# A change to a kernel

A Trainium2 kernel in raw Bass. Each change is traced through the code before it is run; then its result is given, and at the end why.

## The kernel

This version passes the check below. Parts that the changes do not touch are left out, as marked.

~~~python
from contextlib import ExitStack
import numpy as np
import concourse.bass as bass
from concourse import mybir
F32 = mybir.dt.float32
BF16 = mybir.dt.bfloat16
I32 = mybir.dt.int32
U32 = mybir.dt.uint32
ALU = mybir.AluOpType
ACT = mybir.ActivationFunctionType
AX = mybir.AxisListType
P = 128
HEADS = 16
HEAD_DIM = 16
# ... lines 15 to 18 left out
GROUP = 4
TERMS = [(0, 0), (0, 1), (0, 2), (1, 0), (1, 1), (2, 0)]
# ... lines 21 to 24 left out
    def __init__(self, c):
        self.c = c
        self.parity = c % 2
        self.home = c % 4
    def plus(self, n):
        return Seq(self.c + n)
class Signal:
    def __init__(self, sem, per, primed=0):
        self.sem, self.per, self.primed = sem, per, primed
    def due(self, s, n):
        return s.c * self.per + n > 0
    def at(self, s, n):
        value = s.c * self.per + n + self.primed
        assert value > 0, "nothing to wait for, or prime it"
        return value
def tower(nc, x, weight, w_qk, w_v, w_o, w_gate, w_exp, rope, ident, identb, mask, tables, out):
    B, S, _ = out.shape
    DEPTH, D = weight.shape
    C = D // P
    T = S // P
    E = w_gate.shape[2]
    G = HEADS // GROUP
    CAP = P + B * S
# ... lines 48 to 54 stand in the diff
        n = min(GROUP, 512 // ((i + 1) * P))
        U1 += [(i, h, n) for h in range(0, GROUP, n)]
    for j in range(T):
        n = min(GROUP, 512 // ((T - j) * P))
        U2 += [(j, h, n) for h in range(0, GROUP, n)]
    N1, N2 = len(U1), len(U2)
    A1, A2 = N1 * G, N2 * G
    RING = 8
    assert N1 == N2 == 11 and E <= HEADS and C * D <= W
    LEAD = N1 + 7
    S1B, S2B, PVB, MB = 0, 3, 5, 6
    XB, YB = (0, 1), (2, 3, 4)
    with ExitStack() as ctx:
        def sb(name, shape, dt=F32):
            return ctx.enter_context(nc.sbuf_tensor(name, shape, dt))
        def signal(name, per, primed=0):
            return Signal(ctx.enter_context(nc.semaphore(name)), per, primed)
        wqk = sb("wqk", [P, C, 4, P])
        wv = sb("wv", [P, C, HEADS * VD])
        wo = sb("wo", [P, C, D + E])
        wg = sb("wg", [P, C, E])
        we = sb("we", [P, C, E, D])
        trig = sb("trig", [P, 2, S])
# ... lines 78 to 81 left out
        before = sb("before", [P, 2, P], BF16)
        cnt = sb("cnt", [P, E])
        pad = sb("pad", [P, W // 4])
        tok = sb("tok", [P, T])
        tab = sb("tab", [1, E + 64 + E * E + 2 * NT])
        ids_all = sb("ids_all", [P, B, T], I32)
        ids = sb("ids", [P, T], I32)
        emb = [sb(f"emb{p}", [P, T, D]) for p in range(4)]
# ... lines 90 to 94 left out
        xn = sb("xn", [P, T, D])
        xnT = sb("xnT", [P, C, S])
        turn = sb("turn", [P, 2, 2, S])
        qk = sb("qk", [P, 2, 2, S])
        parts = sb("parts", [P, 3, 2, 2, S], BF16)
        stacks = [[sb(f"{t}s{p}", [P, HEADS, S], BF16) for p in range(2)] for t in "qk"]
        qs, ks = ([half[0:TROWS + MROWS, :, :] for half in pair] for pair in stacks)
        VN = T * HEADS * 2 * HEAD_DIM
        vbuf = sb("vbuf", [P, 2 * VN])
        vaug = [vbuf[:, p * VN:(p + 1) * VN].rearrange("p (i h d) -> p i h d", i=T, h=HEADS)
                for p in range(2)]
        negm = sb("negm", [P, 2, GROUP, T])
        mrest = sb("mrest", [P, 2, GROUP, T])
        mparts = sb("mparts", [P, 2, MROWS, GROUP, T], BF16)
        mrow = sb("mrow", [MROWS * T * GROUP, 2, P], BF16)
        probs = sb("probs", [P, RING, 512])
        oT = sb("oT", [P, 2, S])
        rden = sb("rden", [P, 2, T * GROUP])
        attn = sb("attn", [P, T, D])
        bT = sb("bT", [P, C, S])
        logit = sb("logit", [P, T, E])
        gate = sb("gate", [P, 2, T, E])
        gmax = sb("gmax", [P, 2, T])
        xr = sb("xr", [P, T, W])
        xn2 = xr[:, :, 0:D]
        h2 = xr[:, :, D:2 * D]
        wo_rows = xr[:, 0, 0:C * D].rearrange("p (c k) -> p c k", c=C)
        onehot = sb("onehot", [P, T, E], BF16)
        slot = sb("slot", [P, 2, T, E])
        pos = sb("pos", [P, 2, T])
        done = sb("done", [1, E])
        shift = sb("shift", [1, E + 1])
        tiles = sb("tiles", [1, 2, NT], I32)
# ... lines 128 to 134 stand in the diff
        NORM_STEPS = 2 * T + 2 + 3 * 3 + 1
        ids_in = signal("ids_in", 0)
        consts = signal("front_consts", 0)
        consts2 = signal("later_consts", 0)
        experts_in = signal("experts_in", 0)
        s_init = signal("init", 0)
        ids_cp = signal("ids_copied", 1)
        emb_zero = signal("emb_zero", 1)
        rows_in = signal("rows_in", 16 * T)
        n_step = [signal("front_norm_step", NORM_STEPS), signal("back_norm_step", NORM_STEPS, 1)]
        xn_rdy = signal("xn_ready", T)
        xt_ps = signal("xT_in_psum", C)
        xt_rdy = signal("xT_ready", C)
        qk_ps = signal("qk_in_psum", 4)
        v_ps = signal("v_in_psum", 2)
        v_rdy = signal("v_ready", 2)
        turned = signal("rope_products", 8)
        roped = signal("rope_sums", 4)
        high = signal("high_parts", 2)
        less = signal("rests", 2)
        middle = signal("middle_parts", 2)
        low = signal("low_parts", 2)
        stacked = [signal(f"stacked_half{x}", 16 * 4 * len(TERMS)) for x in range(2)]
        s1_ps = signal("scores_in_psum", A1)
        s1_max = signal("maxima", A1)
        m_step = signal("maxima_split_step", 3 * G)
        m_rdy = signal("maxima_split", G)
        mt_ps = signal("maxT_in_psum", G)
        mt_rdy = signal("maxT_ready", G)
        m_in = [signal(f"max_rows_in{p}", 16 * G // 2) for p in range(2)]
# ... lines 165 to 168 left out
        ot_rdy = signal("oT_ready", G)
        o_ps = signal("o_in_psum", G)
        rd_rdy = signal("denominators", G)
        at_rdy = signal("attn_ready", G)
# ... lines 173 to 181 left out
        centred = signal("gate_weights_centred", 0)
        wog_ps = signal("gate_columns_in_psum", 0)
        wog_rdy = signal("gate_columns_ready", 0)
        lg_ps = signal("last_logits_in_psum", 0)
        lg_rdy = signal("logits_ready", T)
        g_step = signal("gate_step", 5)
        we_rdy = signal("experts_with_identity", 0)
        r_ps = signal("ranks_in_psum", 1)
        r_step = signal("route_step", 6, 1)
        p_rdy = signal("positions_ready", 1)
        routed = signal("rows_routed", 16 * T)
        xr_free = signal("routed_rows_free", 1, 1)
        pad_set = signal("pad_set", 0)
        padded = signal("pads_written", 0)
        ta_step = signal("first_tiles_step", 0)
        tb_step = signal("later_tiles_step", 0)
        tile_in = [signal(f"tile{u}_in", 16) for u in range(RT)]
        xi_ps = signal("tileT_in_psum", 0)
        xi_rdy = signal("tileT_ready", 0)
        y_ps = signal("y_in_psum", 0)
        y_rdy = signal("y_ready", 0)
        y_out = [signal(f"y{u}_scattered", 16) for u in range(RT)]
        waited = signal("waited", 0)
# ... lines 205 to 211 stand in the diff
        out_rows = out.rearrange("b s d -> (b s) d")
        def schedule(engine, before_first, body, after_last):
            before_first(Seq(-1))
            for c in range(B):
                body(Seq(c), c == 0, c == B - 1)
            after_last(Seq(B - 1))
        def p_unit(k, u):
            j, _, n = u
            w = (T - j) * P
            return probs[:, k % RING, 0:n * w].rearrange("p (h w) -> p h w", w=w)
        def stack(engine, f, half, part, t, only=slice(None)):
            part_rdy = (high, middle, low)[part]
            engine.wait_ge(part_rdy.sem, part_rdy.at(f, t + 1))
            dst = (qs, ks)[t][f.parity]
            heads = slice(half * HEADS // 2, (half + 1) * HEADS // 2)
            rows = [(2 * n + eo, eo) for n, term in enumerate(TERMS) if term[t] == part for eo in range(2)]
            for r, eo in rows[only]:
                engine.dma_start(dst[r:TROWS:TROWS // PAIRS, heads, :],
                                 parts[half * P // 2:(half + 1) * P // 2, part, t, eo, :])\
                    .then_inc(stacked[half].sem, 16)
        def misc(m):
            return MB + m % 2
        M0, M1 = MB, MB + 1
        @block.sync
        def _(sp):
            sp.dma_start(ids_all[:, :, :], x).then_inc(ids_in.sem, 16)
            for dst, src in ((idf, ident), (wqk, w_qk), (trig, rope), (wv, w_v)):
                sp.dma_start(dst[:], src).then_inc(consts.sem, 16)
            for dst, src in ((idb, identb), (causal, mask[0]), (rank, mask[1]),
                             (before, tables[0]), (cnt, tables[1]), (tok, tables[2]), (tab, tables[3]), (wg, w_gate)):
                sp.dma_start(dst[:], src).then_inc(consts2.sem, 16)
            for p in range(2):
                sp.dma_start(ks[p][TROWS:TROWS + MROWS, :, :], tables[4]).then_inc(consts2.sem, 16)
            def max_rows(s, g):
                sp.wait_ge(mt_rdy.sem, mt_rdy.at(s, g + 1))
                sp.dma_start(qs[s.parity][TROWS:TROWS + MROWS, g * GROUP:(g + 1) * GROUP, :]
                             .rearrange("a h (i n) -> a (h i) n", n=P),
                             mrow[:, g % 2, :]).then_inc(m_in[g % 2].sem, 16)
            def start(s):
                f = s.plus(1)
                sp.dma_start(wo[:, :, 0:D], w_o[0]).then_inc(consts2.sem, 16)
                stack(sp, f, 0, 0, 0, slice(4, 6))
                stack(sp, f, 0, 0, 1)
                stack(sp, f, 0, 1, 0)
                stack(sp, f, 0, 2, 1)
                for part in range(3):
                    stack(sp, f, 1, part, 0)
                max_rows(f, 0)
                sp.dma_start(wo_rows, w_o[1]).then_inc(wo_rows_in.sem, 16)
                sp.dma_start(we[:], w_exp).then_inc(experts_in.sem, 16)
            def pads(a, b):
                for e in range(a, b):
                    sp.dma_start(routed_rows[e * CAP:e * CAP + P, :].rearrange("p (a w) -> p a w", a=4),
                                 pad[:, :].unsqueeze(1).to_broadcast([P, 4, W // 4])).then_inc(padded.sem, 16)
            def body(s, first, last):
                f, b = s.plus(1), s.plus(-1)
                max_rows(s, 1)
                if last:
                    sp.wait_ge(pad_set.sem, 1)
                    pads(0, E // 2)
                if not last:
                    if s2_ps.due(s, 0):
                        sp.wait_ge(s2_ps.sem, s2_ps.at(s, 0))
                    stack(sp, f, 0, 0, 0)
                    stack(sp, f, 0, 1, 0)
                    stack(sp, f, 0, 0, 1)
                max_rows(s, 2)
                if last:
                    pads(E // 2, E + 1)
                if not last:
                    stack(sp, f, 0, 2, 0)
                    stack(sp, f, 0, 1, 1)
                    stack(sp, f, 0, 2, 1)
                    stack(sp, f, 1, 0, 0)
                max_rows(s, 3)
                if not last:
                    for part, t in ((1, 0), (2, 0), (0, 1), (1, 1), (2, 1)):
                        stack(sp, f, 1, part, t)
                    max_rows(f, 0)
                if not first:
                    sp.wait_ge(routed.sem, routed.at(b, 16 * T))
                    sp.sem_inc(xr_free.sem, 1)
            def load(n):
                u = n % RT
                row = sp.value_load(tiles[0:1, 0, n:n + 1], min_val=0, max_val=E * CAP)
                if n >= RT:
                    sp.wait_ge(y_out[u].sem, n // RT * 16)
                sp.dma_start(xin[u], routed_rows[bass.ds(row, P), :]).then_inc(tile_in[u].sem, 16)
            def end(s):
                sp.wait_ge(ta_step.sem, N_TA)
                for n in range(NA):
                    load(n)
                sp.wait_ge(routed.sem, B * routed.per)
                sp.wait_ge(padded.sem, 16 * (E + 1))
                sp.wait_ge(tb_step.sem, N_TB)
                for n in range(NA, NT):
                    load(n)
                for u in range(RT):
                    sp.wait_ge(y_out[u].sem, len(range(u, NT, RT)) * 16)
            schedule(sp, start, body, end)
        @block.gpsimd
        def _(pool):
            pool.sem_inc(xr_free.sem, xr_free.primed)
            zero = pool.to_reg(0.0)
            pool.wait_ge(ids_in.sem, 16)
            def gather_start(n):
                if rows_in.due(n, 0):
                    pool.wait_ge(rows_in.sem, rows_in.at(n, 0))
                if n.c >= 4:
                    pool.wait_ge(h2_rdy.sem, h2_rdy.at(n.plus(-4), 2))
                pool.sem_inc(waited.sem, 1)
                nc.gpsimd.tensor_copy(ids[:, :], ids_all[:, n.c, :]).then_inc(ids_cp.sem, 1)
                nc.gpsimd.memset(emb[n.home][:, :, :], 0.0).then_inc(emb_zero.sem, 1)
# ... lines 325 to 327 left out
            def gather(n, i):
                nc.gpsimd.indirect_dma_start(
                    out=emb[n.home][:, i, :], out_offset=None, in_=weight,
# ... lines 331 to 372 left out
            def body(s, first, last):
                f, b, n = s.plus(1), s.plus(-1), s.plus(2)
                for t in range(A2):
                    mask_unit(s, t // N2, t % N2)
                    if not last:
                        if t == 24 and n.c + 1 < B:
                            gather_start(n.plus(1))
                        if 25 <= t < 25 + T and n.c + 1 < B:
# ... lines 381 to 399 left out
            def scatter(n):
                u = n % RT
                pool.wait_ge(y_rdy.sem, n + 1)
                pool.sem_inc(waited.sem, 1)
                nc.gpsimd.indirect_dma_start(
                    out=out_rows, in_=y[u], in_offset=None,
                    out_offset=bass.IndirectOffsetOnAxis(ap=xin[u][:, 2 * D:2 * D + 1].bitcast(U32), axis=0),
                    bounds_check=B * S - 1, oob_is_err=False).then_inc(y_out[u].sem, 16)
            def end(s):
                for n in range(ROUTED_AFTER):
# ... lines 410 to 412 left out
                for n in range(ROUTED_AFTER, NT):
# ... lines 414 to 416 left out
        def _(act):
# ... lines 418 to 424 left out
            def v_half(s, k, bank=MB):
# ... lines 426 to 431 left out
                copy(vaug[f.parity][:, 2 * k:2 * k + 2, :, 0:VD],
                     ps[:, bank:bank + 2, 0:HEADS * VD].rearrange("p i (h d) -> p i h d", d=VD), v_rdy)
# ... lines 434 to 458 left out
            def out_T(s, g):
                act.wait_ge(pv_done.sem, pv_done.at(s, (g + 1) * N2))
                if o_ps.due(s, g - 1):
                    act.wait_ge(o_ps.sem, o_ps.at(s, g - 1))
                copy(oT[:, g % 2, :], ps[:, PVB, :], ot_rdy)
# ... lines 464 to 468 left out
            def front_apply(n, i):
                if xt_ps.due(n, 0):
                    act.wait_ge(xt_ps.sem, xt_ps.at(n, 0))
                apply_norm(0, n, emb[n.home], xn, xn_rdy, i)
            def attn_T(s, c):
# ... lines 474 to 477 left out
                copy(bT[:, c, :], ps[:, misc(6 + c), :], aT_rdy)
            def start(s):
# ... lines 480 to 493 left out
                    stack(act, f, 1, part, 1)
                max_row(f, 0, misc(19))
                xT(n, 0)
                xT(n, 1)
            def body(s, first, last):
                f, n = s.plus(1), s.plus(2)
                for t in range(A2):
                    g, k = t // N2, t % N2
                    exp_unit(s, g, k)
                    if k == 3 and not (first and g == 0):
                        out_T(s if g else s.plus(-1), (g - 1) % G)
                    if t in (6, 17, 27 if last else 28):
                        max_row(s, g + 1, (M1, M0, M1 if last else M0)[g])
                    if not last:
                        if t == 7:
                            high_part(f, 0)
                        if t == 11:
                            middle_part(f, 0)
                        if t == 14:
                            high_part(f, 1)
                        if t == 18:
                            middle_part(f, 1)
                        if t in (26, 31):
# ... lines 517 to 532 stand in the diff
            def tile_T(n):
                act.wait_ge(xi_ps.sem, n + 1)
                if n > 1:
                    act.wait_ge(y_ps.sem, n - 1)
# ... lines 537 to 547 stand in the diff
        def _(dve):
            nc.vector.memset(pad[:, :], 1.0).then_inc(pad_set.sem, 1)
            for p in range(2):
                nc.vector.memset(vaug[p], 1.0).then_inc(s_init.sem, 1)
            for sig in (n_step[1], r_step, h2_rdy):
                dve.sem_inc(sig.sem, sig.primed)
            def norm(which, s, src, dst, ready, piece):
                step, st, agg, v = n_step[which], stats[:, which], mv[:, which], nv[:, which]
                done = [0, 1, 2, 3, 4, 8, 9, 10, 13, 16, 19, 20][piece]
                root = v[:, 2, :] if which else rs[:, s.home, :]
                def link(ins):
                    ins.then_inc(step.sem, 1)
                if piece < T:
                    link(nc.vector.bn_stats(st[:, piece, :], src[:, piece, :]))
                elif piece == 4:
                    dve.wait_ge(step.sem, step.at(s, done))
                    if ready.due(s, 0):
                        dve.wait_ge(ready.sem, ready.at(s, 0))
                    dve.sem_inc(waited.sem, 1)
                    for i in range(T):
                        link(nc.vector.bn_aggr(agg[:, i, :], st[:, i, :]))
                elif piece == 5:
                    dve.wait_ge(step.sem, step.at(s, done))
                    link(nc.vector.tensor_scalar(v[:, 0, :], agg[:, :, 1], EPS, None, ALU.add))
                elif piece == 6:
# ... lines 573 to 575 left out
                elif piece < 10:
# ... lines 577 to 582 left out
                    link(nc.vector.scalar_tensor_tensor(out=root if piece == 9 else v[:, 2, :],
                                                        in0=v[:, 3, :], scalar=1.5,
                                                        in1=v[:, 2, :], op0=ALU.add, op1=ALU.mult))
                elif piece == 10:
# ... lines 587 to 589 left out
                else:
                    assert done == step.per
# ... lines 592 to 595 left out
            def front_norm(f, piece):
                if piece == 0:
                    dve.wait_ge(rows_in.sem, rows_in.at(f, 16 * T))
                if piece == 11:
                    if xt_ps.due(f, 0):
                        dve.wait_ge(xt_ps.sem, xt_ps.at(f, 0))
                norm(0, f, emb[f.home], xn, xn_rdy, piece)
            def back_norm(k, piece):
                if piece < T:
                    dve.wait_ge(h2_rdy.sem, h2_rdy.at(k, piece // 2 + 1))
                norm(1, k, h2, xn2, xn2_rdy, piece)
# ... lines 607 to 633 left out
            def divide(s, g, bank):
# ... lines 635 to 643 left out
                nc.vector.tensor_tensor(
# ... lines 645 to 647 left out
                    ALU.mult).then_inc(at_rdy.sem, 1)
# ... lines 649 to 652 left out
            def residual(s, half):
# ... lines 654 to 658 left out
                nc.vector.tensor_tensor(h2[:, 2 * half:2 * half + 2, :], emb[k.home][:, 2 * half:2 * half + 2, :],
                                        ps[:, MB:MB + 2, 0:D], ALU.add).then_inc(h2_rdy.sem, 1)
            def last_residual(k, half):
                dve.wait_ge(wo_ps.sem, wo_ps.at(k, half + 1))
                dve.wait_ge(xr_free.sem, xr_free.at(k, 0))
                nc.vector.tensor_tensor(h2[:, 2 * half:2 * half + 2, :], emb[k.home][:, 2 * half:2 * half + 2, :],
                                        ps[:, MB + half, :].rearrange("p (i d) -> p i d", i=2),
                                        ALU.add).then_inc(h2_rdy.sem, 1)
            def last_logits(k):
                dve.wait_ge(lg_ps.sem, 1)
                for i in range(T):
                    logits(k, i, ps[:, PVB, i * E:(i + 1) * E])
# ... lines 671 to 680 left out
            def add_first_heads(s, half):
                e = emb[s.home][:, 2 * half:2 * half + 2, :]
# ... lines 683 to 704 left out
            def positions(s, bank):
                k = s.plus(-1)
                nc.vector.tensor_copy(xr[:, :, 2 * D:W].bitcast(I32),
                                      tok[:, :].unsqueeze(2).to_broadcast([P, T, W - 2 * D]))\
# ... lines 709 to 716 left out
                nc.vector.tensor_scalar(tok[:, :], tok[:, :], float(S), None, ALU.add).then_inc(r_step.sem, 1)
# ... lines 718 to 723 left out
            def ahead(s, t):
                n = t + LEAD
                return (s if n < A1 else s.plus(1)), n // N1 % G, n % N1
            def start(s):
                f, n = s.plus(1), s.plus(2)
                for piece in range(12):
                    front_norm(f, piece)
# ... lines 731 to 740 left out
                    nc.vector.tensor_tensor(qk[:, t, :, :], qk[:, t, :, :], parts[:, 0, t, :, :],
                                            ALU.subtract).then_inc(less.sem, 1)
                for t in range(2):
                    dve.wait_ge(middle.sem, middle.at(f, t + 1))
                    nc.vector.tensor_tensor(parts[:, 2, t, :, :], qk[:, t, :, :], parts[:, 1, t, :, :],
                                            ALU.subtract).then_inc(low.sem, 1)
                dve.wait_ge(consts2.sem, 16 * N_CONST2)
                for piece in range(12):
                    front_norm(n, piece)
                for t in range(A1 - LEAD, A1):
                    maximum(*ahead(s, t))
                    if t == A1 - LEAD + N1 - 1:
                        split_max(f, 0)
            def body(s, first, last):
                f, b, n = s.plus(1), s.plus(-1), s.plus(2)
                for t in range(A1):
                    if not last or t + LEAD < A1:
                        maximum(*ahead(s, t))
                    if t % N1 == 3 and not (last and t // N1 == G - 1):
                        split_max(*ahead(s, t)[0:2])
                    if not last:
                        if t in (1, 4):
# ... lines 763 to 770 stand in the diff
                        if t == (6 if last else 10):
                            divide(b, G - 1, misc(4 if last else 5))
                        if t in ((13, 16) if last else (20, 23)):
                            residual(s, t // (16 if last else 23))
                        if t == (17 if last else 32):
                            choose(s)
                        for piece in (
                                {14: (0, 1), 18: (2, 3), 20: (4,)} if last else
                                {21: (0,), 22: (1,), 24: (2, 3), 26: (4, 5), 27: (6, 7), 28: (8,), 30: (9,),
                                 31: (10,)}).get(t, ()):
                            back_norm(b, piece)
                        if t == 38 and not last:
                            positions(s, M0)
                    if first and t == 11:
                        centre_gate()
                    if first and t == 14:
                        gate_columns()
                    if t in (18, 29, 40):
                        divide(s, t // N1 - 1, M1)
                    if t == 26 and last:
                        positions(s, M0)
                        for piece in range(5, 12):
                            back_norm(b, piece)
# ... lines 794 to 804 left out
            number = cut(E + 64 + E * E, NT)
            first_row = cut(E + 64 + E * E + NT, NT)
# ... lines 807 to 819 left out
            def tile_ends(sig):
                t = tw[:, 1, 0:E * E].rearrange("p (e f) -> p e f", f=E)
                step(sig, nc.vector.tensor_tensor(t, below, per.unsqueeze(1).to_broadcast([1, E, E]), ALU.mult))
                step(sig, nc.vector.tensor_reduce(ends, t, AX.X, ALU.add))
            def tile_experts(sig, n):
                o = tw[:, 2, 0:n * E].rearrange("p (j e) -> p j e", e=E)
                step(sig, nc.vector.tensor_tensor(o, ends.unsqueeze(1).to_broadcast([1, n, E]),
                                                  number[:, 0:n].unsqueeze(2).to_broadcast([1, n, E]), ALU.is_le))
                step(sig, nc.vector.tensor_reduce(expert[:, 0:n], o, AX.X, ALU.add))
            def tile_hops(sig, n):
                o = tw[:, 2, 0:n * E].rearrange("p (j e) -> p j e", e=E)
                w = tw[:, 3, 0:n * E].rearrange("p (j e) -> p j e", e=E)
                step(sig, nc.vector.tensor_tensor(w, o, hop.unsqueeze(1).to_broadcast([1, n, E]), ALU.mult))
                step(sig, nc.vector.tensor_reduce(row[:, 0:n], w, AX.X, ALU.add))
            def first_tiles():
                sig = ta_step
                tile_counts(sig, fills1, ALU.is_ge)
                tile_ends(sig)
                tile_experts(sig, NA)
                step(sig, nc.vector.tensor_scalar(hop, per, float(-P), float(CAP), ALU.mult, ALU.add))
                tile_hops(sig, NA)
                step(sig, nc.vector.tensor_tensor(tiles[:, 0, 0:NA], row[:, 0:NA], first_row[:, 0:NA], ALU.add))
                step(sig, nc.vector.tensor_copy(tiles[:, 1, 0:NA], expert[:, 0:NA]))
                step(sig, nc.vector.tensor_tensor(begun, ends, per, ALU.subtract))
                step(sig, nc.vector.tensor_scalar(begun, begun, float(NA), None, ALU.min))
                step(sig, nc.vector.tensor_scalar(ended, ends, float(NA), None, ALU.min))
                step(sig, nc.vector.tensor_tensor(done[:, :], ended, begun, ALU.subtract))
                step(sig, nc.vector.memset(shift[:, E:E + 1], float(2 * E * CAP)))
                assert k[0] == N_TA
                k[0] = 0
            def later_tile_counts():
# ... lines 851 to 860 stand in the diff
                tile_hops(sig, n)
                step(sig, nc.vector.tensor_tensor(row[:, 0:n], row[:, 0:n], first_row[:, 0:n], ALU.add))
                step(sig, nc.vector.tensor_tensor(row[:, 0:n], row[:, 0:n], shift[:, 0:1].to_broadcast([1, n]),
                                                  ALU.add))
                step(sig, nc.vector.tensor_scalar(tiles[:, 0, NA:NT], row[:, 0:n], float(-P), float(E * CAP),
                                                  ALU.add, ALU.min))
                step(sig, nc.vector.tensor_scalar(tiles[:, 1, NA:NT], expert[:, 0:n], float(E - 1), None, ALU.min))
                assert k[0] == N_TB, k
            def tile_sum(n):
                dve.wait_ge(y_ps.sem, n + 1)
                nc.vector.tensor_tensor(y[n % RT], ps[:, YB[n % 3], 0:D], y[n % RT], ALU.add)\
                    .then_inc(y_rdy.sem, 1)
            def tile_sums(a, b):
                for n in range(a, b):
# ... lines 875 to 906 stand in the diff
            pe.sem_inc(aT_ps.sem, aT_ps.primed)
            pe.wait_ge(pad_set.sem, 1)
            pe.wait_ge(s_init.sem, 1)
            for i in range(WARM[0] + WARM[1]):
                if i == WARM[0]:
                    pe.wait_ge(n_step[0].sem, n_step[0].at(Seq(0), T))
                pe.matmul(ps[:, PVB, :], pad[:, 0:P], vbuf[:, 0:512], start=True, stop=True)
            pe.wait_ge(consts.sem, 16 * N_CONST)
            def turn_rows(src, bank, c, done):
                for i in range(T):
                    mm = pe.transpose(ps[:, bank, i * P:(i + 1) * P], src[:, i, c * P:(c + 1) * P], idf[:, :])
                mm.then_inc(done.sem, 1)
            def turn_xn(n, c):
                pe.wait_ge(xn_rdy.sem, xn_rdy.at(n, T))
                turn_rows(xn, MB + c, c, xt_ps)
            def project_qk(f, n, c, bank):
                mm = pe.matmul(ps[:, bank, :], wqk[:, c, n, :], xnT[:, c, :],
                               start=(c == 0), stop=(c == C - 1))
                if c == C - 1:
                    mm.then_inc(qk_ps.sem, 1)
            def tokens_by(src, w, tile, done, bank=MB):
                for c in range(C):
# ... lines 929 to 947 left out
            def turn_out(s, g, bank):
                pe.wait_ge(ot_rdy.sem, ot_rdy.at(s, g + 1))
                for i in range(T):
                    mm = pe.transpose(ps[:, bank, i * P:(i + 1) * P], oT[:, g % 2, i * P:(i + 1) * P], idf[:, :])
                mm.then_inc(o_ps.sem, 1)
# ... lines 953 to 974 left out
            def pass2_unit(s, g, k):
# ... lines 976 to 982 left out
                for x_ in range(n):
                    hd = g * GROUP + h0 + x_
                    mm = pe.matmul(ps[:, S2B + at % 2, x_ * w:(x_ + 1) * w],
                                   ks[s.parity][:, hd, j * P:(j + 1) * P], qs[s.parity][:, hd, j * P:S],
                                   start=True, stop=True)
                mm.then_inc(s2_ps.sem, 1)
            def pv(s, g, j):
# ... lines 990 to 995 left out
                for k in units:
                    _, h0, nh = U2[k]
                    pr = p_unit(g * N2 + k, U2[k])
                    for x_ in range(nh):
                        hh = h0 + x_
                        mm = pe.matmul(ps[32 * hh:32 * hh + 32, PVB, j * P:S],
# ... lines 1002 to 1014 left out
            def last_logits():
                for i in range(T):
                    for c in range(C):
                        mm = pe.matmul(ps[:, PVB, i * E:(i + 1) * E], bT[:, c, i * P:(i + 1) * P],
                                       wo[:, c, D:D + E], start=(c == 0), stop=(c == C - 1))
                mm.then_inc(lg_ps.sem, 1)
# ... lines 1021 to 1028 left out
            def ahead(s, t):
                n = t + LEAD
                return (s if n < A1 else s.plus(1)), n // N1 % G, n % N1
            def start(s):
# ... lines 1033 to 1054 left out
                for t in range(A1 - LEAD, A1):
                    pass1_unit(*ahead(s, t))
                    if t == A1 - 5:
                        pe.wait_ge(v_rdy.sem, v_rdy.at(f, 2))
                        turn_max(f, 0, misc(19))
# ... lines 1060 to 1062 left out
            def body(s, first, last):
                f, b, n = s.plus(1), s.plus(-1), s.plus(2)
                for t in range(A2):
# ... lines 1066 to 1069 left out
                    if k in (2, 3) and not (first and g == 0):
                        pv(s if g else b, (g - 1) % G, k)
# ... lines 1072 to 1075 left out
                    if t == 0 and not last:
                        pe.wait_ge(xt_rdy.sem, xt_rdy.at(f, 1))
                        project_qk(f, 0, 0, misc(0))
                    if t == 1 and not last:
                        pe.wait_ge(xt_rdy.sem, xt_rdy.at(f, 2))
                        project_qk(f, 0, 1, misc(0))
                    if t in (2, 3) and not last:
                        project_qk(f, 1, t - 2, misc(1))
                    if t in (4, 5) and not last:
                        pe.wait_ge(turned.sem, turned.at(f, 2))
                        project_qk(f, 2, t - 4, misc(2))
                    if t == 5 and last:
                        pe.wait_ge(r_step.sem, r_step.at(b, 0))
                        turn_out(b, G - 1, misc(4))
                    if t == 6:
                        if not last:
                            pe.wait_ge(turned.sem, turned.at(f, 4))
                        else:
                            pe.wait_ge(at_rdy.sem, at_rdy.at(b, 3))
                        turn_max(s, 1, misc(3))
                    if t in (7, 8) and not last:
                        pe.wait_ge(turned.sem, turned.at(f, 6))
                        project_qk(f, 3, t - 7, misc(4))
# ... lines 1099 to 1107 left out
                    if t == 10 and not first and not last:
                        pe.wait_ge(mt_rdy.sem, mt_rdy.at(s, 2))
                        turn_out(b, G - 1, misc(5))
                    if t == (8 if last else 13) and not first:
                        if not last:
                            pe.wait_ge(turned.sem, turned.at(f, 8))
                        pe.wait_ge(at_rdy.sem, at_rdy.at(b, G))
                        turn_rows(attn, misc(6), 0, aT_ps)
                    if t == (9 if last else 15) and not first:
                        if last:
                            pe.wait_ge(mt_rdy.sem, mt_rdy.at(s, 2))
                        turn_rows(attn, misc(7), 1, aT_ps)
# ... lines 1120 to 1125 left out
                    if t == 17:
# ... lines 1127 to 1132 left out
                        turn_max(s, 2, misc(8))
                    if t == 18:
# ... lines 1135 to 1140 left out
                        turn_out(s, 0, M1)
# ... lines 1142 to 1145 left out
                    if t == 20 and not first and not last:
                        pe.wait_ge(at_rdy.sem, at_rdy.at(s, 1))
# ... lines 1148 to 1154 left out
                    if t in (25, 26) and not last:
                        if first:
                            pe.wait_ge(mt_rdy.sem, mt_rdy.at(s, 3))
                            pe.wait_ge(at_rdy.sem, at_rdy.at(s, 1))
# ... lines 1159 to 1161 left out
                    if t == 27 and last:
                        pe.wait_ge(at_rdy.sem, at_rdy.at(s, 1))
# ... lines 1164 to 1167 left out
                    if t == 29:
# ... lines 1169 to 1172 left out
                        turn_out(s, 1, M1)
# ... lines 1174 to 1176 left out
                    if t == 31 and not last:
                        pe.wait_ge(at_rdy.sem, at_rdy.at(s, 2))
                        tokens_by(xnT, wv, 3, v_ps)
                    if t == 33 and last:
                        pe.wait_ge(at_rdy.sem, at_rdy.at(s, 2))
                        pe.wait_ge(r_step.sem, r_step.at(s, 0))
                        turn_rows(attn, misc(6), 0, aT_ps)
                    if t in (35, 36) and last:
                        pe.wait_ge(aT_rdy.sem, aT_rdy.at(s, 1))
                        pe.wait_ge(s1_max.sem, s1_max.at(s, A1))
                        first_heads(2 * t - 70, XB[t - 35])
                        first_heads(2 * t - 69, XB[t - 35])
                    if t == 36 and not first and not last:
                        pe.wait_ge(v_rdy.sem, v_rdy.at(f, 2))
                        ranks(s, M0)
                    if t == 38 and not last:
                        pe.wait_ge(v_rdy.sem, v_rdy.at(f, 2))
                        turn_max(f, 0, M1)
                    if t == 40:
                        if not last:
                            pe.wait_ge(mt_rdy.sem, mt_rdy.at(f, 1))
                        else:
                            pe.wait_ge(at_rdy.sem, at_rdy.at(s, 2))
                        turn_out(s, 2, M1)
                    if t == 42 and n.c < B:
                        if not first:
                            pe.wait_ge(r_step.sem, r_step.at(b, 3))
                        turn_xn(n, 0)
# ... lines 1205 to 1212 stand in the diff
                if n < 2:
                    pe.wait_ge(emb_sum.sem, n + 1)
                else:
                    pe.wait_ge(xi_rdy.sem, n - 1)
                for c in range(C):
                    mm = pe.transpose(ps[:, XB[n % 2], c * P:(c + 1) * P], xin[u][:, c * P:(c + 1) * P], idf[:, :])
                mm.then_inc(xi_ps.sem, 1)
            def expert_tile(n):
                e = pe.value_load(tiles[0:1, 1, n:n + 1], min_val=0, max_val=E - 1)
                pe.wait_ge(xi_rdy.sem, n + 1)
                if n > 2:
                    pe.wait_ge(y_rdy.sem, n - 2)
                if n == 0:
                    pe.wait_ge(s1_max.sem, s1_max.at(Seq(B - 1), A1))
                if n == 1:
                    pe.wait_ge(exped.sem, exped.at(Seq(B - 1), A2))
                for c in range(C):
                    mm = pe.matmul(ps[:, YB[n % 3], 0:D], xinT[:, n % 2, c, :],
                                   we[:, c, bass.ds(e, 1), :].rearrange("p a d -> p (a d)"),
                                   start=(c == 0), stop=(c == C - 1))
                mm.then_inc(y_ps.sem, 1)
            def expert_tiles(a, b):
                for n in range(a, b):
                    if n + 1 not in (NA, NT):
                        turn_tile(n + 1)
                    expert_tile(n)
# ... lines 1239 to 1264 stand in the diff
                turn_tile(NA)
                expert_tile(NA)
                turn_tile(NA + 1)
                expert_tiles(NA + 1, NT)
            schedule(pe, start, body, end)
def kernel(x, L0_tok_weight, L0_attn_W_qkv, L0_attn_W_o, L0_ffn_gate_w, L0_ffn_expert_w):
    import ml_dtypes
    import concourse.bacc as bacc
    from concourse.bass_utils import run_bass_kernel_spmd
    D = L0_tok_weight.shape[1]
    B, S = x.shape
    E = L0_ffn_gate_w.shape[0]
    C = D // P
    def chunks(w_t):
        return np.ascontiguousarray(w_t.reshape(C, P, -1).transpose(1, 0, 2))
    wqkv = np.asarray(L0_attn_W_qkv)
    w_qk = np.stack([wqkv[t * D:(t + 1) * D].reshape(2, HEADS // 2, PAIRS, 2, D)[:, :, :, eo]
                     .transpose(0, 2, 1, 3).reshape(P, D)
                     for t in range(2) for eo in range(2)])
    w_qk = np.ascontiguousarray(w_qk.transpose(2, 0, 1).reshape(C, P, 4, P).transpose(1, 0, 2, 3))
    w_v = np.zeros((P, C, HEADS, VD), np.float32)
    w_v[:, :, :, 0:HEAD_DIM] = chunks(wqkv[2 * D:].T).reshape(P, C, HEADS, HEAD_DIM)
    w_v[:, :, 0:E, HEAD_DIM] = chunks(np.asarray(L0_ffn_gate_w).T)
    w_v = w_v.reshape(P, C, HEADS * VD)
    w_exp = np.asarray(L0_ffn_expert_w).transpose(2, 0, 1).reshape(C, P, E, D).transpose(1, 0, 2, 3)
    inv = np.float32(ROPE_THETA) ** (np.arange(0, HEAD_DIM, 2, dtype=np.float32) / np.float32(HEAD_DIM))
    ang = np.arange(S, dtype=np.float32)[None, :] / inv[:, None].astype(np.float32)
    cos, sin = (np.tile(np.repeat(f(ang).astype(np.float32), HEADS // 2, axis=0), (2, 1)) for f in (np.cos, np.sin))
# ... lines 1293 to 1295 left out
    cap = P + B * S
    nt = B * S // P + E - 1
    before = np.stack([np.triu(np.ones((P, P)), 1), np.ones((P, P))], axis=1).astype(ml_dtypes.bfloat16)
    cnt = np.tile(np.arange(E, dtype=np.float32) * cap + P, (P, 1))
    tok = np.ascontiguousarray(np.arange(S, dtype=np.float32).reshape(S // P, P).T)
# ... lines 1301 to 1304 left out
    arrays = {
        "x": np.ascontiguousarray(np.asarray(x).reshape(B, S // P, P).transpose(2, 0, 1)),
# ... lines 1307 to 1312 left out
        "ones": np.ones((MROWS, HEADS, S), ml_dtypes.bfloat16),
# ... lines 1314 to 1317 left out
    out = nc.dram_tensor("out", (B, S, D), F32, kind="ExternalOutput").ap()
# ... lines 1319 to 1322 left out
~~~

## The check

Each version is built for the chip and then run in the instruction-level simulator with its race detector on. The run must end, and the outputs must be finite and agree with the reference within bounds. A version can fail by a data race, a semaphore race, a deadlock, NaN or inf, wrong values, a read of memory that it has not written, or a refusal by the build. The simulator fills memory that was never written with NaN and refuses most reads of bytes that still belong to an earlier tile. The race detector takes semaphore waits and drains, with what follows from them, as order. Queue order serves between TensorE's matmuls and transposes, except in the row-tile case below; on another engine it does not order a compute instruction's write after an earlier compute instruction's read, whatever the distance. It also counts as data races, when nothing orders them, two engines on one PSUM bank and 32-partition quadrant, reads included; two matmuls from different row tiles of one tiling mode into one bank and quadrant; and two Pool instructions in which different Q7 cores both read or both write the same 16 partitions, the cores being counted from each operand's start partition. A wait on an engine's compute instruction covers its earlier compute instructions. Most reads of SBUF or PSUM bytes last written under another tensor's name are refused, padding included.

## Change 1, to the kernel above

~~~diff
--- before.py
+++ after.py
@@ -48,7 +48,7 @@
     W = 2 * D + 4
     NT = B * S // P + E - 1
     NA = (B - 1) * S // P - (E - 1)
-    RT = 10
+    RT = 20
     assert RT < NA and B % 2 == 0 and S == 512
     U1, U2 = [], []
     for i in range(T):
@@ -128,7 +128,10 @@
         tw = turn[0:1, :, :, :].rearrange("p t e s -> p (t e) s")[:, :, 0:NT * E]
         tn = qk[0:1, 0, :, :].rearrange("p a s -> p (a s)")[:, 0:8 * NT].rearrange("p (a n) -> p a n", n=NT)
         spare = [pair[0].rearrange("p h s -> p (h s)").bitcast(F32) for pair in stacks]
-        xin = [spare[u % 2][:, u // 2 * W:(u // 2 + 1) * W] for u in range(RT)]
+        xin = [spare[u % 2][:, u // 2 * W:(u // 2 + 1) * W] for u in range(HEADS * S // 2 // W * 2)]
+        xin += [vbuf[:, u * W:(u + 1) * W] for u in range(VN // W)]
+        xin += [rows.rearrange("p i d -> p (i d)")[:, 0:W] for rows in (emb[0], emb[1], xn)]
+        assert len(xin) == RT
         y = [row[:, D:2 * D] for row in xin]
         xinT = xnT.rearrange("p c s -> p (c s)")[:, 0:2 * D].rearrange("p (u c n) -> p u c n", u=2, c=C)
         ps = ctx.enter_context(nc.psum_tensor("ps", [P, 8, 512], F32))
@@ -205,7 +208,7 @@
         block = ctx.enter_context(nc.Block())
         N_CONST, N_CONST2 = 4, 11
         N_TA, N_TB = 17, 16
-        ROUTED_AFTER = 7
+        ROUTED_AFTER = 8
         N_INIT = 2
         WARM = (11, 4)
         routed_rows = nc.dram_tensor("routed_rows", (E * CAP + P, W), F32, kind="Internal").ap()
@@ -517,16 +520,14 @@
                             v_half(s, t // 31)
                         if t == 38:
                             max_row(f, 0, M1)
-                        if 19 <= t < 19 + T and n.c < B:
-                            front_apply(n, t - 19)
+                        if 20 <= t < 20 + T and n.c < B:
+                            front_apply(n, t - 20)
                         if 32 <= t < 32 + T and not first:
                             apply_norm(1, s.plus(-1), h2, xn2, xn2_rdy, t - 32)
                         if t in (42, 43) and n.c < B:
                             xT(n, t - 42)
                     if t == 33 and last:
                         attn_T(s.plus(1), 0)
-                    if t == 43 and last:
-                        tile_T(0)
                     if not first:
                         if t in ((8, 9) if last else (13, 15)):
                             attn_T(s, t % 8 if last else t // 15)
@@ -537,11 +538,11 @@
                 copy(xinT[:, n % 2, :, :].rearrange("p c n -> p (c n)"), ps[:, XB[n % 2], 0:D], xi_rdy)
             def end(s):
                 e = s.plus(1)
+                out_T(s, G - 1)
+                tile_T(0)
                 tile_T(1)
-                out_T(s, G - 1)
-                tile_T(2)
                 attn_T(e, 1)
-                for n in range(3, NT):
+                for n in range(2, NT):
                     tile_T(n)
             schedule(act, start, body, end)
         @block.vector
@@ -763,8 +764,8 @@
                             products(f, 0, t // 4, misc(t // 4))
                         if t in (6, 9):
                             products(f, 1, t // 9, misc((2, 4)[t // 9]))
-                        for piece in {0: (0, 1), 2: (2,), 3: (3,), 5: (4,), 7: (5, 6, 7), 8: (8,), 13: (9,),
-                                      17: (10,)}.get(t, ()):
+                        for piece in {0: (0, 1), 2: (2,), 3: (3,), 5: (4,), 7: (5, 6, 7), 13: (8,),
+                                      17: (9, 10)}.get(t, ()):
                             if n.c < B:
                                 front_norm(n, piece)
                     if not first:
@@ -851,10 +852,12 @@
                 sig = tb_step
                 tile_counts(sig, fills, ALU.is_gt)
                 step(sig, nc.vector.tensor_tensor(per, per, done[:, :], ALU.subtract))
-                tile_ends(sig)
+            def later_tile_ends():
+                tile_ends(tb_step)
+            def later_tile_experts():
+                tile_experts(tb_step, NT - NA)
             def later_tile_rows():
                 sig, n = tb_step, NT - NA
-                tile_experts(sig, n)
                 step(sig, nc.vector.scalar_tensor_tensor(out=shift[:, 0:E], in0=ends, scalar=float(-P),
                                                          in1=cnt[0:1, :], op0=ALU.mult, op1=ALU.add))
                 step(sig, nc.vector.tensor_tensor(hop, shift[:, 1:E + 1], shift[:, 0:E], ALU.subtract))
@@ -875,32 +878,37 @@
                     tile_sum(n)
             def end(s):
                 e = s.plus(1)
-                tile_sum(0)
                 divide(s, G - 1, misc(5))
-                tile_sums(1, 3)
+                tile_sums(0, 2)
                 dve.wait_ge(emb_sum.sem, 2)
                 dve.sem_inc(waited.sem, 1)
                 last_residual(s, 0)
                 back_norm(s, 0)
                 back_norm(s, 1)
                 last_residual(s, 1)
+                tile_sum(2)
                 back_norm(s, 2)
                 back_norm(s, 3)
+                tile_sum(3)
                 last_logits(s)
                 choose(e)
-                tile_sum(3)
+                tile_sum(4)
                 for piece in range(4, 10):
                     back_norm(s, piece)
                     if piece in (5, 7, 8):
-                        tile_sum({5: 4, 7: 5, 8: 6}[piece])
+                        tile_sum({5: 5, 7: 6, 8: 7}[piece])
                 positions(e, PVB)
                 back_norm(s, 10)
                 back_norm(s, 11)
-                tile_sums(7, ROUTED_AFTER + 1)
+                tile_sum(8)
                 later_tile_counts()
-                tile_sums(ROUTED_AFTER + 1, ROUTED_AFTER + 3)
+                tile_sum(9)
+                later_tile_ends()
+                tile_sum(10)
+                later_tile_experts()
+                tile_sum(11)
                 later_tile_rows()
-                tile_sums(ROUTED_AFTER + 3, NT)
+                tile_sums(12, NT)
             schedule(dve, start, body, end)
         @block.tensor
         def _(pe):
@@ -1205,8 +1213,6 @@
                     if t == 43 and n.c < B:
                         pe.wait_ge(at_rdy.sem, at_rdy.at(s, 3))
                         turn_xn(n, 1)
-                    if t == 43 and last:
-                        turn_tile(0)
             def turn_tile(n):
                 u = n % RT
                 pe.wait_ge(tile_in[u].sem, (n // RT + 1) * 16)
@@ -1239,26 +1245,29 @@
             def end(s):
                 e = s.plus(1)
                 pv(s, G - 1, 2)
-                turn_tile(1)
                 pv(s, G - 1, 3)
+                turn_tile(0)
+                pe.wait_ge(at_rdy.sem, at_rdy.at(s, 3))
+                turn_out(s, G - 1, misc(5))
                 pe.wait_ge(ta_step.sem, N_TA)
                 pe.wait_ge(we_rdy.sem, C)
                 expert_tile(0)
-                turn_tile(2)
-                pe.wait_ge(at_rdy.sem, at_rdy.at(s, 3))
-                turn_out(s, G - 1, misc(5))
-                expert_tile(1)
+                turn_tile(1)
                 pe.wait_ge(at_rdy.sem, at_rdy.at(s, G))
                 turn_rows(attn, misc(7), 1, aT_ps)
-                turn_tile(3)
-                expert_tile(2)
+                expert_tile(1)
+                turn_tile(2)
                 pe.wait_ge(aT_rdy.sem, aT_rdy.at(s, C))
                 for tile in range(T):
                     last_heads(tile, MB + tile // 2)
-                last_logits()
+                expert_tile(2)
+                turn_tile(3)
                 expert_tile(3)
                 turn_tile(4)
-                expert_tiles(4, 6)
+                last_logits()
+                expert_tile(4)
+                turn_tile(5)
+                expert_tiles(5, 6)
                 ranks(e, PVB)
                 expert_tiles(6, NA)
                 pe.wait_ge(tb_step.sem, N_TB)
~~~

### Trace

1. The diff, in order.
- RT goes from 10 to 20; it feeds `xin`, `y`, `tile_in`, `y_out`.
- `xin` becomes slots in `spare`, then `vbuf`, then `emb[0]`, `emb[1]`, `xn`.
- ROUTED_AFTER goes from 7 to 8.
- ACT body: `front_apply` moves from t=19..22 to 20..23; `tile_T(0)` leaves t=43.
- ACT end: `out_T`, `tile_T(0)`, `tile_T(1)`, `attn_T(e, 1)`, then tiles from 2.
- DVE body: front piece 8 moves from t=8 to 13, piece 9 from 13 to 17.
- DVE: `later_tile_counts/ends/experts/rows` are split; the end is reordered around `tile_sum`.
- PE: `turn_tile(0)` leaves t=43; the end is reordered (banks 0 to 7, `y_ps`, `xi_ps`, `lg_ps`).

2. Sizes. `C * D <= W` with W = 2D+4 and D a multiple of 128 allows C = 2, D = 256, W = 516. Spare half: 16*512//2 = 4096 fp32; 4096//516 = 7, times 2 = 14 slots, the last ending at 3612. VN = 4*16*32 = 2048; 2048//516 = 3 slots, ending at 1548. Three more give 20 = RT. An `emb` or `xn` row has 1024 fp32, so 0:516 fits.

3. Does `RT < NA` hold? NA = 4(B-1)-(E-1). B and E are not printed. B = 8, E = 8 gives 21 > 20 and NT = 39; NT*E = 312 fits the 512 columns of `turn`. With B = 6 the assert could not hold. B = 8 fits the code's even-B rule and four homes, but is an inference.

4. Does a load hit `vaug[0]` while it is in use? Slots 14..16 end at 1548 < 2048, inside `vaug[0]`. The last sequence has odd parity since `B % 2 == 0`, so it uses `vaug[1]`. The last PE reader of `vaug[0]` is `pv(b, 3, k)` at PE t=2,3 of the last body. SP loads only after `sp.wait_ge(ta_step.sem, N_TA)`. SP's last body also waits `routed.at(b, 16*T)`, which needs positions of b, issued by DVE at t=26 after `divide(b, G-1, ...)` at t=6. That chain goes through `o_ps`, `ot_rdy` and `pv_done`, so the PE reads are ordered.

5. Are `emb[0]`, `emb[1]` and `xn` free? With B = 8 the last sequence 7 has home 3, and its `last_residual` reads `emb[3]`; sequence 6 has home 2. Home 0 was last sequence 4, home 1 sequence 5, whose residual runs in body 6. `gather_start` needs `n.c + 1 < B`, so no sequence 8 is gathered. The last `front_apply` writing `xn` is body 5, for sequence 7; PE reads it at t=42,43 there. The projections of body 6 read the copies, and DVE waits on them long before `ta_step`. B = 10 would put the last home at 1 and collide; the assert alone does not exclude it. The three names chosen are free for B a multiple of 4.

6. Slot reuse. For n = 0..19 `load` has no `y_out` wait; n = 20 waits `y_out[0] >= 16`, scatter 0. That scatter waited `y_rdy >= 1`, which follows `y_ps >= 1`, which follows PE's transpose of the slot. The last n = 38 uses slot 18 and waits 16. SP finally waits 32 for u = 0..18 and 16 for u = 19. Every increment on one slot's semaphore is separated by these waits. Reads and writes use the same tensor names, and each load fills all 516 columns, index column included.

7. ACT and DVE body moves. Piece 10 stays at DVE t=17 with 9 directly before it; `start` already runs `range(12)` back to back, so each piece carries its own dependence (line 587 on is unseen, but `done` gives it 19). Piece 8 at 13 keeps the order 7, 8, 9. ACT applies at 20..23, later than DVE 17, so that wait has more room. The consumer `turn_xn` is at t=42.

8. PE end against ACT. `pv` 2 and 3 finish, ACT `out_T` copies PVB. `turn_tile(0)` waits `tile_in[0] >= 16` and `emb_sum >= 1`, then writes bank 0. `turn_out(s, 3, M1)` waits `at_rdy(s,3)` from DVE t=40 and `ot_rdy(s,4)` from `out_T`, now first on ACT. `expert_tile(0)` needs `xi_rdy >= 1`: `tile_T(0)` follows. `turn_tile(1)` feeds `tile_T(1)`. `turn_rows` into M1 waits `at_rdy(s,G)`, from `divide` which is first on DVE. `expert_tile(1)` needs `xi_rdy >= 2`, met. ACT then takes `attn_T(e,1)`, whose `aT_ps` has been issued, and PE's `aT_rdy` wait passes.

9. Banks. `turn_tile(2)` into bank 0 waits `xi_rdy >= 1`. Tile 0 in bank 2 waits `s1_max`; tile 1 in bank 3 waits `exped`, which also covers tile 2's bank 4. Tile 3, bank 2, waits `y_rdy >= 1`. `tile_T(2)` overwrites `xinT[0]` after `y_ps >= 1`. `last_logits` writes PVB after PE's `ot_rdy(s,4)` wait, so ACT's read of bank 5 is ordered. `last_heads` use M0 and M1 after `aT_rdy(s,C)`.

10. PE against DVE: is there a cycle? DVE `tile_sums(0,2)` needs `y_ps >= 2`, and `expert_tile(1)` needs only the divide before it. `last_residual` needs `last_heads`, before tile 2. `tile_sum(2)` needs `y_ps >= 3` and PE tile 2 has no `y_rdy` wait. `tile_sum(3)` precedes DVE `last_logits`; PE issues tile 3 before its logits. Tile 4 needs `y_rdy >= 2`, tile 5 needs 3, both summed before the logits wait. `ranks` waits on `choose(e)`, which precedes `tile_sum(4)`. Tile 6 needs 4, tile 7 needs 5, both met by DVE without waiting on later PE work.

11. Pool: scatters 0..7 come before routing and need `y_rdy >= 8`; pieces 5, 7, 8 sum tiles 5, 6, 7 before `positions`. DVE then needs tiles 8..11, whose largest demand is `y_rdy >= 9`, given by `tile_sum(8)`. None uses a slot ≥ 20. Sums run 0,1,2,3,4,5,6,7,8,9,10,11,12.., each once.

12. Later tiles: counts, ends (2 steps), experts (2), rows keep their order and total, so `k[0] == N_TB` still holds. `tw` and `tn` lie in `turn` and `qk`, untouched by `tile_sum`. `later_tile_rows` still defines `sig, n`.

13. Semaphores rise by 20 in all (two per added slot); the printed declarations with the new arrays stay well below the 256 per core which the Trainium skill states.

14. The riskiest new access is the load into `emb[1]` or `vbuf`. It closes on `sp.wait_ge(ta_step.sem, N_TA)` and, for homes, on B being a multiple of 4. No cycle or unordered access appears in the printed lines; the remaining risk is unprinted aliases and shapes. The forecast is a pass.

Verdict before the run: it passes the check (chance of passing: 83 in 100).

### Result

The version failed with a data race.

~~~text
RaceCondition: Single-core race (core 0)
WRITE(out) without proper synchronization with prior op WRITE(out) that updates y9_scattered to 16, but this WRITE only waited on y9_scattered >= 0. Both are SDMA packets (numbered per (queue, engine) ring, over the whole run, in the order their producers registered them): prior is packet #73 on SWDGE queue 0 (qPoolDynamic) engine 6; current is packet #88 on SWDGE queue 0 (qPoolDynamic) engine 0: different SDMA engines of one queue, and nothing but a waited semaphore orders packets across engines. Remedy: wait the earlier DMA's semaphore before issuing the later one, or keep every packet of on [cut]
Prior Instruction I-2761 :  PL DMACopy out=[dt.float32@out_set:[[256, 4096], [1, 256]]] in=[dt.float32@ks0_set+2320:[[4096, 128], [1, 256]], dt.uint32@ks0_set+2576:[[4096, 128], [1, 1]], R[Pool_val_4095_2759]] queue=qPoolDynamic mode=Copy oob_is_err=False cce_op=AluOpType.bypass single_packet=False ant_dge_precooked=False  update:S[y9_scattered]+=16
Current Instruction I-2836 :  PL DMACopy out=[dt.float32@out_set:[[256, 4096], [1, 256]]] in=[dt.float32@qs0_set+1288:[[4096, 128], [1, 256]], dt.uint32@qs0_set+1544:[[4096, 128], [1, 1]], R[Pool_val_4095_2834]] queue=qPoolDynamic mode=Copy oob_is_err=False cce_op=AluOpType.bypass single_packet=False ant_dge_precooked=False  update:S[y4_scattered]+=16
~~~

## Trying a fix

Offset 2320 in `ks0` is `y[9]`, 1288 in `qs0` is `y[4]`: two unordered scatters to `out`. The packet numbers 73 and 88 differ by 15, so these are likely tiles 9 and 24. First tiles are full ones counted forward; later tiles step back by P from `cnt`, so an expert's lowest later tile can overlap its last finished tile and write those tokens again. Tile n's load follows scatters up to n - RT. By the reuse wait, with RT = 10 tile 24 came after scatter 14; with `RT = 20` only after scatter 4. The ring size had hidden a data-dependent order. A repair must put every later scatter after the first-tile scatters that it can share rows with. Waiting on `y_out` in Pool's `scatter`, at n == NA, supplies that and leaves loads and compute free. The message is cut in its remedy.

~~~diff
--- before.py
+++ after.py
@@ -403,4 +403,7 @@
             def scatter(n):
                 u = n % RT
+                if n == NA:
+                    for v in range(RT):
+                        pool.wait_ge(y_out[v].sem, len(range(v, NA, RT)) * 16)
                 pool.wait_ge(y_rdy.sem, n + 1)
                 pool.sem_inc(waited.sem, 1)
~~~

Before scatter NA, Pool waits for the full count of every slot over tiles 0 to NA - 1: 32 on slot 0 and 16 elsewhere if NA is 21. Those scatters are already issued, so no cycle arises, and each slot's next increment comes after the wait. Later tiles cover disjoint rows, and pad indices are out of bounds. The remaining risk is another fault past tile 24 that the first one hid. Chance of passing: 88 in 100.

The patched version passed the check.

The run confirms that ordering later-tile scatters after the first-tile ones removes the race, though the patched version was not run on a chip. The patch cures it for every overlap, giving up overlap between scatters that share no row. The two packet numbers belong to different rings; the slots, not their difference, fix tiles 9 and 24. Separately, `B % 2 == 0` should become `B % 4 == 0`, since `xin` uses `emb[0]` and `emb[1]`.

## Why change 1 failed

Two DMA writes that can reach the same destination rows need a completion wait between them. The Trainium skill's DMA page says that nothing orders DMAs across the 16 engines, and that the full semaphore increment is what shows that the data has landed. Before the change, the reuse wait in `load` supplied this for tiles at least ten apart, which was enough for the rows of this run.

Each token is routed as one row to one expert, so both writes should carry the same bytes. If so, their order would not change the result; this was not run on a chip.

The trace in hindsight. Step 6 is true as far as it goes, but it treated `y_out` only as protection of the input slot: "Every increment on one slot's semaphore is separated by these waits." It never asked what else the wait `n // RT * 16` ordered. At the old RT it also kept a scatter into `out_rows` behind the one ten tiles earlier, and doubling RT doubled that distance.

Step 12 checked the order and count of the later-tile steps, not which rows they select. The `shift` line counts back from `cnt` by whole tiles, while the first tiles use `fills1` with `ALU.is_ge`. The two groups are aligned from opposite ends and may share rows. The lines that define `fills` and `fills1` are left out, so which rows each group selects, and that later tiles do not overlap one another, cannot be fully checked in the printed code. Step 11 compared scatters with `y_rdy` but never compared their destinations.

Step 14 therefore named slot loads as the riskiest access and overlooked the writes to `out`. The printed `load` and `scatter` hold no wait that puts the reported pair in order.

Step 3's inference of B = 8 is borne out by the 4096 rows in the message. Its E = 8 remains unconfirmed, though `RT < NA` then requires E of at most 8.

To carry over. When a ring of buffers is made deeper, list everything that its reuse wait ordered, including DMA writes to a shared destination from different slots, and check whether those destinations can overlap.
